# A change to a kernel

A Trainium2 kernel in raw Bass. Each change is traced through the code before it is run; then its result is given, and at the end why.

## The inputs

From the reference program:

~~~python
kernel_name = 'mk_prb_d2_jaxref_r8_d4d57d'
~~~

The reference program's inputs, by name, type and shape:

~~~text
L0_attn_X: float32 [8, 256, 128]
L0_attn_ln_g: float32 [128]
L0_attn_ln_b: float32 [128]
L0_attn_W_up1: float32 [256, 128]
L0_attn_conv_w: float32 [256, 1, 4]
L0_attn_conv_b: float32 [256]
L0_attn_W_ll: float32 [288, 256]
L0_attn_b_ll: float32 [288]
L0_attn_A_log: float32 [256, 16]
L0_attn_W_up2: float32 [256, 128]
L0_attn_W_down: float32 [128, 256]
L0_attn_b_down: float32 [128]
L0_ffn_Wr: float32 [128, 8]
L0_ffn_W1: float32 [8, 128, 512]
L0_ffn_b1: float32 [8, 512]
L0_ffn_W2: float32 [8, 512, 128]
L0_ffn_b2: float32 [8, 128]
L1_attn_Wq: float32 [8, 16, 16]
L1_attn_Wk: float32 [8, 16, 16]
L1_attn_Wv: float32 [8, 16, 16]
L1_attn_W1: float32 [128, 128]
L1_attn_W2: float32 [128, 128]
L1_attn_gn_w: float32 [128]
L1_attn_gn_b: float32 [128]
L1_ffn_Wr: float32 [128, 16]
L1_ffn_br: float32 [16]
L1_ffn_W1: float32 [16, 128, 512]
L1_ffn_b1: float32 [16, 512]
L1_ffn_W2: float32 [16, 512, 128]
L1_ffn_b2: float32 [16, 128]
~~~

## The kernel

This version passes the check below. Parts that the changes do not touch are left out, as marked.

~~~python
from contextlib import ExitStack
import concourse.bass as bass
from concourse import mybir
F32 = mybir.dt.float32
BF16 = mybir.dt.bfloat16
I32 = mybir.dt.int32
U32 = mybir.dt.uint32
ALU = mybir.AluOpType
ACT = mybir.ActivationFunctionType
AX = mybir.AxisListType
P = 128
NB, L = 8, 256
T = NB * L
NT = T // P
CH = 512
NC = T // CH
DI, N, K = 256, 16, 4
NH2 = DI // P
LP = L + K
HID = 512
HC = HID // P
E0, KTOP = 8, (T * 2) // 8
E1 = 16
SLOTT = 48
SLOTS = SLOTT * P
YLAG = 6
LAG = 3
HEADS, HD = 8, 16
SC = 384
# ... lines 30 to 32 left out
PB = HID + P
# ... lines 34 to 52 left out
def layer_pair(nc, x, cf, mask_d, bits_i, bits_f, cols, conv_t, w_up1, w_up2, w_ll, a_log, a_log_t, w_down,
               wr0, w1_0, w2_0, b2_0, wq, wk, wv, wg, wo, wr1, br1, w1_1, w2_1, b_1, out):
    ctx = ExitStack()
    with ctx:
        def sb(name, shape, dt=F32):
            return ctx.enter_context(nc.sbuf_tensor(name, shape, dt))
        def sem(name):
            return ctx.enter_context(nc.semaphore(name))
        bank = [ctx.enter_context(nc.psum_tensor(f"bank{i}", [P, 512], F32)) for i in range(8)]
        acc = sb("acc", [P, NT, P])
        xnw = sb("xnw", [P, NT, ROW1])
        xn = xnw[:, :, 0:P]
        xnT = sb("xnT", [P, T])
        hbuf = sb("hbuf", [P, 2, HC, CH])
# ... lines 67 to 69 left out
        xm = sb("xm", [P, NH2, T])
        gate = sb("gate", [P, NH2, T])
        delta = sb("delta", [P, NH2, T])
# ... lines 73 to 81 left out
        bcur = sb("bcur", [N, 2, L])
        ccur = sb("ccur", [N, 2, L])
# ... lines 84 to 90 left out
        ident = sb("ident", [P, P])
# ... lines 92 to 98 left out
        onesb = sb("onesb", [P, P], BF16)
# ... lines 100 to 114 left out
        sc = sb("sc", [P, NT, E1])
# ... lines 116 to 118 left out
        bis = early[:, 0:3 * ROUNDS * E0].bitcast(I32).rearrange("p (r c e) -> p r c e", c=3, e=E0)
# ... lines 120 to 124 left out
        thr = sb("thr", [P, E0], I32)
        cand = sb("cand", [P, 3, E0], I32)
        inc = sb("inc", [P, 3, E0], I32)
# ... lines 128 to 134 left out
        posi, quoi, modi = (early[:, 2560 + 128 * k:2688 + 128 * k].bitcast(I32) for k in range(3))
# ... lines 136 to 140 left out
        idx = zf[:, 896:896 + 4 * E0].bitcast(I32)
# ... lines 142 to 144 left out
        xmf = xm[:, :, :].rearrange("p h t -> p (h t)")
# ... lines 146 to 149 left out
        rows = nc.dram_tensor("token_rows", [T, ROW], F32, kind="Internal").ap()
        moe = nc.dram_tensor("expert_sums", [T, P], F32, kind="Internal").ap()
        latef = delta[:, :, :].rearrange("p h t -> p (h t)")
        maskd = latef[:, 0:HEADS * SC].rearrange("p (h c) -> p h c", h=HEADS)
        centre = latef[:, HEADS * SC:HEADS * SC + P]
        average = latef[:, HEADS * SC + P:HEADS * SC + 2 * P]
        zs = z2p[:, :, :].rearrange("p b l -> p (b l)")
        wqs, wks, wvs, wgs, wos = (zs[:, k * P:(k + 1) * P] for k in (0, 1, 2, 4, 5))
        wr1s = zs[:, 3 * P:3 * P + E1]
        wvr = zs[:, 2 * P:3 * P + E1]
        br1s = zs[:, 6 * P:6 * P + E1]
        w1r = bd[:, :, :, :, :].rearrange("p a c n t -> p (a c n t)")[:, 0:E1 * HID].rearrange("p (e h) -> p e h", e=E1)
        w2r = arena[:, :].rearrange("p (e c d) -> p e c d", e=E1, c=HC)
        w1f = w1b[:, :, :].rearrange("p a h -> p (a h)")
        w2f = w2b[:, :, :, :].rearrange("p a c d -> p (a c d)")
# ... lines 165 to 186 stand in the diff
        vm = [v.rearrange("p (t h d) -> p t h d", t=2, h=HEADS) for v in vmf]
        pbuf = hbuf[:, 1, :, 0:SC]
        vtok = gate[:, 1, :].rearrange("p (t d) -> p t d", t=NT)
# ... lines 190 to 196 stand in the diff
                 "cb_ready m_ready m_evac yg_ready dn_ready dn_evac "
# ... lines 198 to 205 stand in the diff
        def expert_steps(stages):
            for s in range(E0 + 3):
                for lag, f in stages:
                    if 0 <= s - lag < E0:
                        f(s - lag)
        Z2_BANK = (4, 5, 6, 1)
        def slot_steps(eng, stages):
            def step(t, u):
                for lag, f in stages:
                    k = t - lag
                    if not isinstance(k, int) or 0 <= k < SLOTT:
                        f(k, (u - lag) % 8)
            for t in range(8):
                step(t, t)
            with eng.Fori(0, SLOTT // 8 - 1) as i:
                for u in range(8):
                    step(i * 8 + (8 + u), u)
            for t in range(SLOTT, SLOTT + 5):
                step(t, t % 8)
        def later(k, n):
            return not isinstance(k, int) or k >= n
        dve_at = {}
        @block.vector
        def _(dve):
# ... lines 230 to 233 left out
            def norm_stats(source, nth, q):
# ... lines 235 to 240 left out
                link(V.tensor_scalar(bn[:, 4 * q:4 * q + 4, 8], bn[:, 4 * q:4 * q + 4, 7], EPS, None, ALU.add))
                dve_at[nth, q] = link.n
            def normalize(dst, source, nth, q):
                dve.wait_ge(S["norm_root"], 4 * nth + q + 1)
                link(V.reciprocal(bn[:, 4 * q:4 * q + 4, 10], bn[:, 4 * q:4 * q + 4, 9]))
                for t in range(4 * q, 4 * q + 4):
                    link.more(V.tensor_scalar(dst[:, t, :], source[:, t, :], bn[:, t, 6:7], bn[:, t, 10:11],
                                              ALU.subtract, ALU.mult))
                dve.wait_ge(S["dve_link"], link.n)
                dve.sem_inc(S["norm_ready"], 1)
            def normalize_by(q):
                dve.wait_ge(S["norm_root"], 4 + q + 1)
                t = slice(4 * q, 4 * q + 4)
# ... lines 254 to 269 left out
            dve.sem_inc(S["dve_done"], 2)
# ... lines 271 to 291 left out
            with dve.Fori(0, ROUNDS // 4) as j:
                link.loop(j, 28)
                for r in range(4):
# ... lines 295 to 299 left out
                    dve.sem_inc(S["cnt_in"], 1)
# ... lines 301 to 310 left out
            dve.sem_inc(S["cnt_in"], 1)
# ... lines 312 to 314 left out
            dve.sem_inc(S["cnt_in"], 1)
            link(V.tensor_scalar(need[:, :], cnt[:, 0, :], -1.0, float(KTOP), ALU.mult, ALU.add))
            dve.wait_ge(S["cnt_out"], ROUNDS + 2)
            def part(c):
# ... lines 319 to 323 left out
            def rounded(c):
                dve.wait_ge(S["exp_r"], c + 1)
                V.tensor_scalar(rests[c], exps[c], 1.0, -1.0, ALU.add, ALU.add).then_inc(S["w_less_1"], 1)
# ... lines 327 to 345 left out
            dve.sem_inc(S["cnt_in"], 1)
            link(V.tensor_tensor(gts[:, :, :], choice, s0, ALU.mult))
            dve.sem_inc(S["gates_ready"], 1)
# ... lines 349 to 397 left out
            def finish(b, par):
# ... lines 399 to 405 left out
                dve.sem_inc(S["y_free"], 1)
                V.tensor_tensor(yg[:, par, :, :], yg[:, par, :, :], gate[:, :, bass.ds(b * L, L)], ALU.mult).then_inc(S["yg_ready"], 1)
            def main(b, par):
                for s in range(16):
# ... lines 410 to 412 left out
                    for r in range(2):
                        m = V.tensor_tensor_scan(zb[:, s % 8, r, :], bank[s % 4][:, r * L:(r + 1) * L], abar[:, s % 8, r, :],
                                                 0.0, ALU.add, ALU.mult)
# ... lines 416 to 418 left out
                    elif later(b, 1):
                        mult(b - 1, 15)
                    if s == 4 and later(b, 1):
# ... lines 422 to 431 left out
            dve.sem_inc(S["dve_done"], 1)
            for q in range(4):
                dve.wait_ge(S["pe_done"], q + 2)
                t = acc[:, 4 * q:4 * q + 4, :].rearrange("p t d -> p (t d)")
                V.tensor_tensor(t, t, bank[q % 2][:, :], ALU.add).then_inc(S["dve_done"], 1)
# ... lines 437 to 441 left out
            def indices(e):
                dve.wait_ge(S["cp_ready"], e + 1)
                pair = bank[7][:, 0:8].rearrange("p (q c) -> p q c", c=2)
                link(V.tensor_reduce(idxf, pair, AX.X, ALU.add))
                V.tensor_copy(idx[:, 4 * e:4 * e + 4], idxf).then_inc(S["id_ready"], 1)
            def gated(e):
# ... lines 448 to 451 left out
                link(V.tensor_tensor(y, bank[4 + e % 2][:, :].rearrange("p (q d) -> p q d", q=4),
                                     b2b[:, e % 2, None, :].broadcast_to([P, 4, P]), ALU.add))
                V.tensor_tensor(y, y, xg[:, e % 4, :, P + e:P + e + 1].broadcast_to([P, 4, P]), ALU.mult).then_inc(S["ye_ready"], 1)
            expert_steps(((0, one_hot), (0, indices), (3, gated)))
            dve.sem_inc(S["layer0"], 1)
            def layer0_sum(q):
                dve.wait_ge(S[f"moe_in{q}"], 16)
                link(V.tensor_tensor(acc[:, 4 * q:4 * q + 4, :], acc[:, 4 * q:4 * q + 4, :], xn[:, 4 * q:4 * q + 4, :], ALU.add))
            for q in range(5):
                if q < 4:
                    layer0_sum(q)
                    norm_stats(acc, 2, q)
# ... lines 464 to 469 stand in the diff
            link(V.tensor_tensor(sc[:, :, :], sc[:, :, :], br1s[:, None, :].broadcast_to([P, NT, E1]), ALU.add))
            softmax_less_max(E1, "act_link", 6, sc[:, :, :], "smax1")
            oh = [zs[:, 1024 + 256 * w:1280 + 256 * w].rearrange("p (t e) -> p t e", t=NT) for w in range(2)]
            pre = [zs[:, 1536 + 256 * w:1792 + 256 * w].rearrange("p (t e) -> p t e", t=NT) for w in range(2)]
            ek = selb[:, :, :].rearrange("p n m -> p (n m)").bitcast(F32)[:, 0:SLOTT * E1].rearrange("p (k e) -> p k e", e=E1)
            within = bank[5][:, 0:NT * E1].rearrange("p (t e) -> p t e", t=NT)
            total = bank[5][:, NT * E1:2 * NT * E1].rearrange("p (t e) -> p t e", t=NT)
            def best(half):
# ... lines 478 to 484 left out
            def chosen(w):
                link(V.tensor_copy(ixf[:, w, :], ix8[:, :, w]))
                link(V.tensor_tensor(oh[w], iota_e[:, None, :].broadcast_to([P, NT, E1]),
                                     ixf[:, w, :, None].broadcast_to([P, NT, E1]), ALU.is_equal))
            def either():
                link(V.tensor_tensor(mkb[:, :, :], oh[0], oh[1], ALU.add))
                dve.sem_inc(S["dve_done"], 1)
# ... lines 492 to 495 left out
            def double(cur, d):
                link(V.tensor_copy(pre[1 - cur][:, 0:d, :], pre[cur][:, 0:d, :]))
                link(V.tensor_tensor(pre[1 - cur][:, d:NT, :], pre[cur][:, d:NT, :], pre[cur][:, 0:NT - d, :], ALU.add))
            ti = inc8[:, 0, :]
            def tiles():
                link(V.tensor_tensor(esm[:, 0, :], pre[0][:, NT - 1, :], total[:, NT - 1, :], ALU.add))
                link(V.tensor_scalar(ti, esm[:, 0, :], float(P - 1), None, ALU.add))
# ... lines 503 to 505 left out
            def tile_sums():
                link(V.tensor_tensor_scan(esm[:, 3, :], esm[:, 2, :], esm[:, 1, :], 0.0, ALU.mult, ALU.add))
                link(V.tensor_tensor(esm[:, 4, :], esm[:, 3, :], esm[:, 1, :], ALU.subtract))
                link(V.tensor_scalar(esm[:, 4, :], esm[:, 4, :], float(P), None, ALU.mult))
            def slot_numbers():
                link(V.tensor_tensor(pre[0], pre[0], within, ALU.add))
                link(V.tensor_tensor(pre[0], pre[0], esm[:, 4, None, :].broadcast_to([P, NT, E1]), ALU.add))
            def slots(w):
                link(V.tensor_tensor(oh[w], oh[w], pre[0], ALU.mult))
                link(V.tensor_reduce(ixf[:, w, :], oh[w], AX.X, ALU.add))
                link(V.tensor_copy(slot[:, w, :], ixf[:, w, :]))
            def tile_experts():
                link(V.tensor_tensor(ek, iota_k[:, :, None].broadcast_to([P, SLOTT, E1]),
                                     esm[:, 3, None, :].broadcast_to([P, SLOTT, E1]), ALU.is_ge))
            def tile_experts2():
                link(V.tensor_reduce(ekf[:, :], ek, AX.X, ALU.add))
                link(V.tensor_scalar(eidx[:, :], ekf[:, :], float(E1 - 1), None, ALU.min))
                dve.sem_inc(S["dve_done"], 1)
            def route(b, h):
# ... lines 525 to 544 left out
                if b == 2:
# ... lines 546 to 557 left out
                    if h == 7:
                        dve.sem_inc(S["dve_done"], 1)
# ... lines 560 to 562 left out
            def decay(b, h):
                dve.wait_ge(S["s_ready"], b * 8 + (h + 1))
                dve.wait_ge(S["pm_free"], b * 8 + (h + 5))
                V.tensor_tensor(pbuf[:, h % 4, :], bank[h % 4][:, 0:SC], maskd[:, h, :], ALU.mult).then_inc(S["pm_ready"], 1)
            for b in range(4):
                for h in range(HEADS):
                    decay(b, h)
                    route(b, h)
            with dve.Fori(0, NB - 4) as i:
                for h in range(HEADS):
                    decay(i + 4, h)
            dve.sem_inc(S["dve_done"], 1)
            for q in range(4):
                o = slice(q * CH, (q + 1) * CH)
                rt = hbuf[:, 1, 2 + q % 2, :]
                dve.wait_ge(S["gate_sb"], q + 1)
                link.more(V.tensor_scalar(oT[:, o], oT[:, o], colv[:, C_GB:C_GB + 1], None, ALU.add))
                dve.wait_ge(S["groot"], q + 1)
                link(V.reciprocal(rt, rt))
                link(V.tensor_tensor(rt, bank[q][:, :], rt, ALU.mult))
                V.scalar_tensor_tensor(out=oT[:, o], in0=rt, scalar=colv[:, C_GW:C_GW + 1], in1=oT[:, o],
                                       op0=ALU.mult, op1=ALU.add).then_inc(S["dve_done"], 1)
            for q in range(4):
# ... lines 586 to 602 stand in the diff
            for q in range(4):
                sp.dma_start(acc[:, 4 * q:4 * q + 4, :], xv[:, 4 * q:4 * q + 4, :]).then_inc(S[f"ld_x{q}"], 16)
            sp.dma_start(ident[:, :], cf[:, 0:P]).then_inc(S["ld_i"], 16)
            sp.dma_start(wr0s[:, :], wr0).then_inc(S["ld_r"], 16)
            for dst, src in ((bis[:, :, :, :], bits_i), (bfs[:, :, :, :], bits_f)):
                sp.dma_start(dst, src).then_inc(S["ld_s"], 16)
            for dst, src in ((colv[:, :], cols), (cfs[:, :], cf[:, P:P + 514]),
                             (abar[:, 0:4, :, :].rearrange("p a b l -> p (a b l)"), cf[:, P + 514:])):
                sp.dma_start(dst, src).then_inc(S["ld_c"], 16)
            for k in range(K):
                sp.dma_start(convb[:, k, :], conv_t[k, :].partition_broadcast(P)).then_inc(S["ld_w"], 16)
            for dst, src in ((wup1, w_up1), (wup2, w_up2),
# ... lines 615 to 618 left out
                sp.dma_start(dst, src).then_inc(S["ld_w"], 16)
            def weights1(e):
                if e > 1:
                    sp.wait_ge(S["u_ready"], (e - 1) * HC)
                sp.dma_start(w1b[:, e % 2, :], w1_0[e, :, :]).then_inc(S[f"w1_in{e % 2}"], 16)
            def weights2(e):
                if e > 1:
                    sp.wait_ge(S["ye_ready"], e - 1)
                for dst, src in ((w2b[:, e % 2, :, :].rearrange("p c d -> p (c d)"), w2_0[e, :, :]),
                                 (b2b[:, e % 2, :], b2_0[e, :].partition_broadcast(P))):
                    sp.dma_start(dst, src).then_inc(S[f"w2_in{e % 2}"], 16)
# ... lines 630 to 632 left out
            sp.wait_ge(S["norm_ready"], 4)
            sp.dma_start(rows.rearrange("(t p) r -> p t r", p=P)[:, :, 0:P], xn[:, :, :]).then_inc(S["rows_x"], 16)
            sp.wait_ge(S["gates_ready"], 1)
            sp.dma_start(rows.rearrange("(t p) r -> p t r", p=P)[:, :, P:ROW], gts[:, :, :]).then_inc(S["rows_g"], 16)
            sp.wait_ge(S["dve_done"], 7)
            for dst, src in ((latef[:, 0:HEADS * SC + 2 * P], mask_d), (wqs, wq), (wks, wk), (wvs, wv), (wgs, wg), (wos, wo),
                             (wr1s, wr1), (br1s, br1[0, :].partition_broadcast(P))):
                sp.dma_start(dst, src).then_inc(S["ld_late"], 16)
            def resident(q):
                e = slice(4 * q, 4 * q + 4)
                sp.dma_start(w1r[:, e, :], w1_1.rearrange("e p h -> p e h")[:, e, :]).then_inc(S["ld_w1"], 16)
                sp.dma_start(w2r[:, e, :, :].rearrange("p e c d -> p e (c d)"),
                             w2_1.rearrange("e p h -> p e h")[:, e, :]).then_inc(S["ld_w1"], 16)
# ... lines 646 to 649 left out
                weights2(e)
                if e < 6:
                    resident(e - 2)
            sp.wait_ge(S["added"], 64 * E0)
            for q in range(4):
                sp.dma_start(xn[:, 4 * q:4 * q + 4, :], moe.rearrange("(t p) d -> p t d", p=P)[:, 4 * q:4 * q + 4, :]
                             ).then_inc(S[f"moe_in{q}"], 16)
            sp.wait_ge(S["layer0"], 1)
            sp.dma_start(bias1, b_1).then_inc(S["ld_b"], 16)
# ... lines 659 to 682 stand in the diff
            pe.wait_ge(S["ld_i"], 16)
            def transpose_norm(src, ready, first, quarters=range(4)):
                for q in quarters:
                    pe.wait_ge(S["norm_ready"], ready + q + 1)
                    for r in range(4):
                        m = pe.transpose(bank[first + q][:, r * P:(r + 1) * P], src[:, 4 * q + r, :], ident[:, :])
                    m.then_inc(S["ps_ready"], 1)
            for q in range(5):
                if q < 4:
                    transpose_norm(xn, 0, 0, (q,))
# ... lines 693 to 699 left out
            z2 = hbuf[:, 0, :, :].rearrange("p c (q d) -> p (c q) d", d=P)
            for q in range(4):
                pe.wait_ge(S["norm2_ready"], q + 1)
                for r in range(4):
                    m = pe.transpose(bank[Z2_BANK[q]][:, r * P:(r + 1) * P], z2[:, 4 * q + r, :], ident[:, :])
# ... lines 705 to 708 left out
            def count(i):
                pe.wait_ge(S["cnt_in"], i + 1)
                pe.matmul(bank[5][:, 0:3 * P], onesb[:, :], cmp3[:, :, :, :].rearrange("p c t e -> p (c t e)"),
                          start=True, stop=True).then_inc(S["cnt_out"], 1)
            def count_ties(k):
                pe.wait_ge(S["cnt_in"], ROUNDS + 1 + k)
                if k == 0:
                    pe.matmul(bank[5][:, 0:P], onesb[:, :], cmpb, start=True, stop=True).then_inc(S["cnt_out"], 1)
                else:
                    of = eqb[:, :, :] if k == 1 else chb
                    pe.matmul(bank[5][:, 0:P], onesb[:, :], of, start=True, stop=True)
                    pe.matmul(bank[6][:, 0:P], ltri[:, :], of, start=True, stop=True).then_inc(S["cnt_out"], 1)
            with pe.Fori(0, NC) as j:
                for q in range(4):
                    pe.wait_ge(S["psd_free"], j * 4 + q + 1)
                    h = q % 2
                    if q < 2:
                        for k in range(K):
                            if q * K + k in (0, 2, 5, 7):
                                count(j * 4 + (0, 2, 5, 7).index(q * K + k))
                            m = pe.matmul(bank[q][:, :], wconv[:, k, h * P:(h + 1) * P],
                                          z2p[:, bass.ds(j * 2, 2), k:k + L], start=(k == 0), stop=(k == K - 1))
                    else:
                        m = pe.matmul(bank[q][:, :], wup2[:, h * P:(h + 1) * P],
                                      z2p[:, bass.ds(j * 2, 2), K - 1:K - 1 + L], start=True, stop=True)
# ... lines 734 to 760 left out
            def pro2(b, par):
                pe.wait_ge(S["pro_xe"], b + 1)
                pe.sem_inc(S["pe_past"], 1)
# ... lines 764 to 771 left out
            def down(b, par, last):
# ... lines 773 to 840 left out
            for q in range(4):
                pe.wait_ge(S["dve_done"], 3 if q < 2 else 2 + q)
# ... lines 843 to 862 left out
            def up0(e):
                pe.wait_ge(S[f"w1_in{e % 2}"], 16 * (e // 2 + 1))
                pe.wait_ge(S["xg_sb"], e + 1)
                for c in range(HC):
                    if e:
                        pe.wait_ge(S["h_ready"], (e - 1) * HC + c + 1)
                    else:
                        pe.wait_ge(S["dve_done"], 7)
                    pe.matmul(bank[c][:, :], w1b[:, e % 2, c * P:(c + 1) * P], xgT[:, e % 2, :], start=True, stop=True
                              ).then_inc(S["u_ready"], 1)
            def down0(e):
                pe.wait_ge(S[f"w2_in{e % 2}"], 32 * (e // 2 + 1))
                pe.wait_ge(S["h_ready"], (e + 1) * HC)
# ... lines 876 to 895 left out
            def choices():
                pe.wait_ge(S["dve_done"], 9)
# ... lines 898 to 900 left out
            def project(b, par):
                if not (isinstance(b, int) and b == 0):
                    pe.wait_ge(S["qk_sb"], b)
                pe.sem_inc(S["pe_past"], 1)
# ... lines 905 to 914 left out
            def retain(b, par, h):
# ... lines 916 to 920 left out
                pe.matmul(o[:, P:L], vm[par][:, 1, h, :], pbuf[:, h % 4, L:SC], start=False, stop=(h == HEADS - 1),
                          skip_group_check=True).then_inc(S["pm_free"], 1)
            def attend(b, par, more):
                for h in range(HEADS):
# ... lines 925 to 940 left out
            for h in range(5, HEADS):
# ... lines 942 to 948 left out
            def variance(q):
# ... lines 950 to 952 left out
                pe.matmul(bank[4 + q % 2][:, :], average, hbuf[:, 1, q % 2, :], start=True, stop=True).then_inc(S["gv_ready"], 1)
# ... lines 954 to 956 left out
                pe.matmul(bank[q][:, :], centre, retT[:, q * CH:(q + 1) * CH], start=True, stop=True).then_inc(S["gc_ready"], 1)
            gate_in(2)
            gate_in(3)
            for q in range(4):
                variance(q)
            for q in range(4):
                pe.wait_ge(S["dve_done"], 13 + q)
                for r in range(4):
                    t = 4 * q + r
# ... lines 966 to 973 stand in the diff
                pe.wait_ge(S[f"xs_in{u}"], (k - u) * 2 + 16)
# ... lines 975 to 1011 stand in the diff
            def norm_root(nth, q):
                act.wait_ge(S["dve_link"], dve_at[nth, q])
                nc.scalar.activation(bn[:, 4 * q:4 * q + 4, 9], bn[:, 4 * q:4 * q + 4, 8], ACT.Sqrt).then_inc(S["norm_root"], 1)
            def turned_out(q, first):
                act.wait_ge(S["ps_ready"], first + q + 1)
                nc.scalar.activation(xnT[:, q * CH:(q + 1) * CH], bank[q][:, :], ACT.Copy).then_inc(S["ps_free"], 1)
            def turned2_out(q):
                act.wait_ge(S["ps_ready"], 4 + q + 1)
                nc.scalar.activation(z2p[:, 2 * q:2 * q + 2, K - 1:K - 1 + L], bank[Z2_BANK[q]][:, :].rearrange("p (b l) -> p b l", b=2),
                                     ACT.Identity, scale=colv[:, C_LNG:C_LNG + 1], bias=colv[:, C_LNB:C_LNB + 1]
                                     ).then_inc(S["ps_free"], 1)
            def second_norm(q):
                act.wait_ge(S["shift_ready"], q + 1)
                for t in range(4 * q, 4 * q + 4):
                    m = nc.scalar.activation(z2[:, t, :], xn[:, t, :], ACT.Identity, scale=bn[:, t, 10:11], bias=bn[:, t, 11:12])
                m.then_inc(S["norm2_ready"], 1)
            z2 = hbuf[:, 0, :, :].rearrange("p c (q d) -> p (c q) d", d=P)
# ... lines 1029 to 1040 left out
            link.more(nc.scalar.activation(onesb[:, :], ones_f, ACT.Copy))
            link(nc.scalar.activation(ltri[:, :], cfs[:, 257:385], ACT.Copy))
# ... lines 1043 to 1049 left out
            link.more(nc.scalar.activation(selb[:, :, :].rearrange("p n m -> p (n m)"),
                                           abar[:, 0:4, :, :].rearrange("p a b l -> p (a b l)"), ACT.Copy))
            with act.Fori(0, NC) as j:
                for q in range(4):
                    h = q % 2
                    act.wait_ge(S["psd_ready"], j * 4 + q + 1)
                    act.sem_inc(S["act_past"], 1)
                    if q < 2:
                        nc.scalar.activation(xm[:, h, bass.ts(j, CH)], bank[q][:, :], ACT.Silu,
                                             bias=colv[:, C_CB + h:C_CB + h + 1]).then_inc(S["psd_free"], 1)
                    else:
                        nc.scalar.activation(gate[:, h, bass.ts(j, CH)], bank[q][:, :], ACT.Silu).then_inc(S["psd_free"], 1)
# ... lines 1062 to 1069 left out
            def pro_a(b, par):
# ... lines 1071 to 1075 left out
                nc.scalar.activation(xT[:, par, :, :].rearrange("p c d -> p (c d)"), bank[6][:, :], ACT.Copy).then_inc(S["ee"], 1)
# ... lines 1077 to 1081 left out
                nc.scalar.activation(csp[0:N, par, :], ccur[:, par, :], ACT.Copy).then_inc(S["pro_xe"], 1)
                act.wait_ge(S["pro_xe"], b + 1)
                act.sem_inc(S["csp_hi"], 1)
            def pro_b(b, par):
# ... lines 1086 to 1091 left out
                nc.scalar.activation(csp[32:32 + N, par, :], cres[:, 0, :], ACT.Copy).then_inc(S["csp_mid"], 1)
                act.wait_ge(S["csp_r2"], b + 1)
                nc.scalar.activation(csp[64:64 + N, par, :], cres[:, 1, :], ACT.Copy).then_inc(S["csp_lo"], 1)
# ... lines 1095 to 1101 left out
            def down_a(b, par):
                act.wait_ge(S["dn_ready"], b + 3)
                act.sem_inc(S["act_past"], 1)
                nc.scalar.activation(ymt[:, bass.ds(b * L, L)], bank[6][:, 0:L], ACT.Identity,
                                     bias=colv[:, C_DN:C_DN + 1]).then_inc(S["dn_evac"], 1)
            def main(b, par, more):
                for s in range(16):
                    n2, h = s // 2, s % 2
                    act.wait_ge(S["ab_free"], b * 16 + s + 1)
                    act.sem_inc(S["act_past"], 1)
# ... lines 1112 to 1128 left out
            for c in range(8):
                nc.scalar.activation(logs[c], exps[c], ACT.Ln, bias=1.0).then_inc(S["ln_r"], 1)
            pro_b(0, 0)
            pro_c(0, 0)
            act.wait_ge(S["dve_link"], dve_at["delta"])
# ... lines 1134 to 1142 left out
            def gelus(e):
                if e > 1:
                    act.wait_ge(S["d_ready"], e - 1)
                for c in range(HC):
                    act.wait_ge(S["u_ready"], e * HC + c + 1)
# ... lines 1148 to 1150 left out
            def rows_out(e):
                act.wait_ge(S["xg_ps"], e + 1)
                if e > 1:
                    act.wait_ge(S["u_ready"], (e - 1) * HC)
                nc.scalar.activation(xgT[:, e % 2, :], bank[6][:, :], ACT.Copy).then_inc(S["xg_sb"], 1)
# ... lines 1156 to 1160 left out
            for k in range(6):
                act.wait_ge(S["pe_done"], 6 + k)
                t = slice(3 * k, min(3 * k + 3, NT))
                o = bank[k][:, 0:(t.stop - t.start) * (P + E1)].rearrange("p (t c) -> p t c", c=P + E1)
                nc.scalar.activation(vtok[:, t, :], o[:, :, 0:P], ACT.Copy)
                m = nc.scalar.activation(sc[:, t, :], o[:, :, P:P + E1], ACT.Copy)
            m.then_inc(S["act_link"], 1)
            def qk_out(b, par):
# ... lines 1169 to 1171 left out
                act.sem_inc(S["act_past"], 1)
                nc.scalar.activation(kT[:, par, :], bank[4][:, L:2 * L], ACT.Copy)
                for h in range(HEADS):
                    nc.scalar.activation(qm[:, par, h, :], bank[4][:, 0:L], ACT.Copy, scale=colv[:, C_HEAD + h:C_HEAD + h + 1])
                v4 = vtok[:, bass.ds(b * 2, 2), :].rearrange("p t (h d) -> p t h d", h=HEADS)
                out4 = vmf[par].rearrange("p (t r) -> p t r", t=2)
                step = P + HD
                nc.scalar.activation(out4[:, :, 0:7 * step].rearrange("p t (h r) -> p t h r", r=step)[:, :, :, 0:HD],
                                     v4[:, :, 0:7, :], ACT.Copy)
                nc.scalar.activation(out4[:, :, 7 * step:7 * step + HD], v4[:, :, 7, :], ACT.Copy).then_inc(S["qk_sb"], 1)
            def ret_out(b, par):
                act.wait_ge(S["pm_free"], b * 8 + 16)
                act.sem_inc(S["act_past"], 1)
                nc.scalar.activation(retT[:, bass.ds(b * L, L)], bank[6 + par][:, 0:L], ACT.Copy).then_inc(S["r_free"], 1)
# ... lines 1186 to 1200 left out
            def square(q):
# ... lines 1202 to 1204 left out
                nc.scalar.activation(hbuf[:, 1, q % 2, :], bank[q][:, :], ACT.Square).then_inc(S["gsq_ready"], 1)
            def root(q):
                act.wait_ge(S["gv_ready"], q + 1)
                if q > 1:
                    act.wait_ge(S["dve_done"], 11 + q)
                nc.scalar.activation(hbuf[:, 1, 2 + q % 2, :], bank[4 + q % 2][:, :], ACT.Sqrt, bias=colv[:, C_EPS:C_EPS + 1]
                                     ).then_inc(S["groot"], 1)
            square(0)
            square(1)
            for q in range(4):
# ... lines 1215 to 1231 stand in the diff
            for name, n in (("psd_free", 4), ("ab_free", 8), ("p_ready", 2), ("y_free", 1), ("p_free", 8), ("dn_evac", 1), ("dn_ready", 2),
                            ("pm_free", 8), ("pm_ready", 4),
                            ("r_free", 2)):
                pool.sem_inc(S[name], n)
            link(nc.gpsimd.memset(z2p[:, :, 0:K - 1], 0.0))
# ... lines 1237 to 1243 stand in the diff
                                ).then_inc(S["moe_zero"], 16)
            pool.wait_ge(S["ld_w"], 10 * 16)
            for k in range(K):
                m = nc.gpsimd.tensor_tensor(wconv[:, k, :], wup1, convb[:, k, :], ALU.mult)
            m.then_inc(S["wconv_ready"], 1)
            pool.wait_ge(S["norm_ready"], 4)
            nc.gpsimd.tensor_tensor(acc[:, :, :], acc[:, :, :], xn[:, :, :], ALU.add).then_inc(S["sum_ready"], 1)
            pool.wait_ge(S["psd_free"], 4 + 4 * NC)
            pool.wait_ge(S["scattered"], 16)
            pool.wait_ge(S["moe_zero"], 16)
            def pro_x(b, par):
                if not (isinstance(b, int) and b < 2):
                    pool.wait_ge(S["pro_x"], b - 1)
                pool.sem_inc(S["pool_past"], 1)
                nc.gpsimd.tensor_copy(xcur[:, par, :, :], xm[:, :, bass.ds(b * L, L)]).then_inc(S["xcur_ready"], 1)
            def pro_c(b, par):
# ... lines 1260 to 1262 left out
                nc.gpsimd.tensor_tensor(cres[:, 0, :], ccur[:, par, :], csp[0:N, par, :], ALU.subtract).then_inc(S["csp_r"], 1)
                if not (isinstance(b, int) and b == 0):
                    pool.wait_ge(S["m_ready"], b)
                nc.gpsimd.tensor_tensor(cb[:, par, :], ccur[:, par, :], bcur[:, par, :], ALU.mult).then_inc(S["cb_ready"], 1)
            def pro_m(b, par):
                pool.wait_ge(S["csp_mid"], b + 1)
                pool.sem_inc(S["pool_past"], 1)
                nc.gpsimd.tensor_copy(cmid[:, :], cres[:, 0, :]).then_inc(S["pool_link"], 1)
                pool.wait_ge(S["pool_link"], b + link.n + 1)
                nc.gpsimd.tensor_tensor(cres[:, 1, :], cres[:, 0, :], cmid[:, :], ALU.subtract).then_inc(S["csp_r2"], 1)
            def pro_bd(b, par, n2):
# ... lines 1274 to 1277 left out
                n = slice(2 * n2, 2 * n2 + 2)
# ... lines 1279 to 1282 left out
            def main(b, par, more):
                for s in range(16):
                    pool.wait_ge(S["p_ready"], b * 16 + s + 3)
                    nc.gpsimd.tensor_tensor(zb[:, s % 8, 0, :], zb[:, s % 8, 0, :], zb[:, s % 8, 1, :], ALU.add
# ... lines 1287 to 1300 left out
            for c in range(8):
                pool.wait_ge(S["w_less_1"], c + 1)
                nc.gpsimd.tensor_tensor(rests[c], rests[c], exps[c], ALU.subtract).then_inc(S["rest_ready"], 1)
# ... lines 1304 to 1315 left out
            def gather(e):
# ... lines 1317 to 1319 left out
                for q in range(4):
                    nc.gpsimd.indirect_dma_start(
                        out=xg[:, e % 4, q, :], out_offset=None, in_=rows,
                        in_offset=bass.IndirectOffsetOnAxis(ap=idx[:, 4 * e + q:4 * e + q + 1], axis=0)
                        ).then_inc(S[f"xg_in{e % 4}"], 16)
            def add(e):
# ... lines 1326 to 1328 left out
                for q in range(4):
                    nc.gpsimd.indirect_dma_start(
                        out=moe, out_offset=bass.IndirectOffsetOnAxis(ap=idx[:, 4 * e + q:4 * e + q + 1], axis=0),
                        in_=ye[:, e % 2, q, :], in_offset=None, compute_op=ALU.add).then_inc(S["added"], 16)
            expert_steps(((0, gather), (3, add)))
            pool.wait_ge(S["added"], 64 * E0)
            for v in vmf:
                m = nc.gpsimd.memset(v, 0.0)
            m.then_inc(S["vm_zero"], 1)
# ... lines 1338 to 1345 stand in the diff
            pool.sem_inc(S["b_split"], 1)
            pool.wait_ge(S["scattered"], 16)
# ... lines 1348 to 1368 stand in the diff
    from concourse.bass_utils import run_bass_kernel_spmd as run
    a = {k: np.asarray(v) for k, v in inputs.items()}
    f = np.float32
    r = np.arange(P)
    ident = np.eye(P, dtype=f)
    bid = np.zeros((P, P + 1), f)
    bid[r, r] = 1
    bid[r, r + 1] = -1
    sel = np.zeros((P, N, P), f)
    for part in range(3):
        sel[32 * part + np.arange(N), np.arange(N), :] = 1
    cf = np.concatenate([ident, bid, np.ones((P, P), f), np.triu(np.ones((P, P), f), 1),
                         np.tile(np.arange(P, dtype=f), (P, 1)), np.arange(P, dtype=f)[:, None], sel.reshape(P, -1)], axis=1)
    gam = (1.0 - np.exp(np.linspace(np.log(1.0 / 512.0), np.log(1.0 / 32.0), HEADS))).astype(f)
    diff = np.arange(L)[None, :] - np.arange(L)[:, None]
    dec = np.where(diff >= 0, gam[:, None, None] ** np.where(diff >= 0, diff, 0).astype(f), 0).astype(f)
    head = np.repeat(np.eye(HEADS, dtype=f), HD, axis=0)
    average = (head @ head.T / HD).astype(f)
    mask = np.concatenate([np.concatenate([dec[:, 0:P, :], dec[:, P:L, P:L]], axis=2).transpose(1, 0, 2).reshape(P, -1),
                           ident - average, average], axis=1)
# ... lines 1389 to 1391 left out
    z = lambda v, n: np.ascontiguousarray(v.reshape(n, P).T)
    col = np.zeros((P, 44 + HEADS), f)
# ... lines 1394 to 1400 left out
    col[:, 9:41] = z(a["L0_ffn_b1"], E0 * HC)
# ... lines 1402 to 1405 left out
    def blocks(w):
        o = np.zeros((P, P), f)
        for h in range(HEADS):
            o[h * HD:(h + 1) * HD, h * HD:(h + 1) * HD] = w[h]
        return o
    down = lambda w, e: w.reshape(e, HC, P, P).transpose(0, 2, 1, 3).reshape(e, P, HC * P)
    arrays = dict(
        x=a["L0_attn_X"].reshape(T, P), cf=cf, mask_d=mask, bits_i=rounds((1, 2, 3)).astype(np.int32), bits_f=rounds((1, 3, 1)).astype(f),
        cols=col, conv_t=a["L0_attn_conv_w"].reshape(DI, K).T,
        w_up1=a["L0_attn_W_up1"].T, w_up2=a["L0_attn_W_up2"].T, w_ll=a["L0_attn_W_ll"].T, a_log=a["L0_attn_A_log"],
        a_log_t=a["L0_attn_A_log"].T, w_down=a["L0_attn_W_down"].T, wr0=a["L0_ffn_Wr"], w1_0=a["L0_ffn_W1"],
        w2_0=down(a["L0_ffn_W2"], E0), b2_0=a["L0_ffn_b2"], wq=blocks(a["L1_attn_Wq"]), wk=blocks(a["L1_attn_Wk"]),
        wv=blocks(a["L1_attn_Wv"]), wg=a["L1_attn_W1"], wo=a["L1_attn_W2"], wr1=a["L1_ffn_Wr"], br1=a["L1_ffn_br"].reshape(1, E1),
# ... lines 1419 to 1428 left out
~~~

## The check

Each version is built for the chip and then run in the instruction-level simulator with its race detector on. The run must end, and the outputs must be finite and agree with the reference within bounds. A version can fail by a data race, a semaphore race, a deadlock, NaN or inf, wrong values, a read of memory that it has not written, or a refusal by the build. The simulator fills memory that was never written with NaN and refuses most reads of bytes that still belong to an earlier tile.

## Change 1, to the kernel above

~~~diff
--- before.py
+++ after.py
@@ -165,22 +165,27 @@
         xs = xnT[:, 0:8 * ROW1].rearrange("p (k r) -> p k r", k=8)
         ys = w1f[:, 4 * P:8 * P].rearrange("p (k d) -> p k d", k=4)
         xsT = sb("xsT", [P, 2, P])
-        hs = hbuf[:, 0, :, :].rearrange("p (a b) t -> p a (b t)", a=2)[:, :, 0:HID]
+        w1s = xm[:, 0, 0:2 * HID].rearrange("p (a h) -> p a h", a=2)
+        b1t = xm[:, 1, 0:E1 * HC].rearrange("p (e c) -> p e c", e=E1)
+        b1s = xm[:, 1, E1 * HC:E1 * HC + 2 * HC].rearrange("p (a c) -> p a c", a=2)
+        yw = [xn, zs[:, 0:NT * P].rearrange("p (t d) -> p t d", t=NT)]
         hT = hbuf[:, 1, :, :].rearrange("p (a b) t -> p a (b t)", a=2)[:, :, 0:HID]
         bias1 = w2f[0:E1, 0:PB]
-        bhi = w2f[0:E1, PB:PB + PB // 2].bitcast(BF16)
-        bres = latef[0:E1, HEADS * SC + 2 * P:HEADS * SC + 2 * P + PB]
-        bmid = bcur[:, :, :].rearrange("n a l -> n (a l)")[:, 0:PB // 2].bitcast(BF16)
-        blo = ccur[:, :, :].rearrange("n a l -> n (a l)")[:, 0:PB // 2].bitcast(BF16)
-        b1p = delta[0:3, :, :].rearrange("p h t -> p (h t)").bitcast(BF16).rearrange("p (e h) -> p e h", e=E1)
+        bias2 = bias1[:, HID:PB]
+        bhi = w2f[0:E1, PB:PB + P // 2].bitcast(BF16)
+        bres = latef[0:E1, HEADS * SC + 2 * P:HEADS * SC + 3 * P]
+        bmid = bcur[:, :, :].rearrange("n a l -> n (a l)")[:, 0:P // 2].bitcast(BF16)
+        blo = ccur[:, :, :].rearrange("n a l -> n (a l)")[:, 0:P // 2].bitcast(BF16)
         b2p = zbuf[0:3, 0:2, :, :].rearrange("p a b l -> p (a b l)").bitcast(BF16).rearrange("p (e d) -> p e d", e=E1)
         inc8 = sb("inc8", [P, 1, E1], I32)
         ekf = sb("ekf", [P, SLOTT])
         mkb = sb("mkb", [P, NT, E1], BF16)
         slot = sb("slot", [P, 2, NT], I32)
+        tok2 = sb("tok2", [P, NT], I32)
         eidx = sb("eidx", [P, SLOTT], I32)
         esm = sb("esm", [P, 5, E1])
         xd = nc.dram_tensor("slots_in", [SLOTS, ROW1], F32, kind="Internal").ap()
+        yd = nc.dram_tensor("pair_rows", [2 * T, P], F32, kind="Internal").ap()
         kT = w1f[:, 0:2 * L].rearrange("p (a l) -> p a l", a=2)
         qm = xm[:, :, :].rearrange("p a (h l) -> p a h l", h=HEADS)
         vmf = [zf, gate[:, 0, :]]
@@ -190,7 +195,7 @@
         oT = gate[:, 1, :]
         retT = hbuf[:, 0, :, :].rearrange("p c t -> p (c t)")
         C_LNG, C_LNB, C_CB, C_BD, C_BB, C_BC, C_DN, C_B10, C_GW, C_GB, C_EPS, C_HEAD = 0, 1, 2, 4, 6, 7, 8, 9, 41, 42, 43, 44
-        names = ("act_past pe_past pool_past "
+        names = ("act_past dve_past pe_past pool_past "
                  "ld_x0 ld_x1 ld_x2 ld_x3 ld_i ld_r ld_s sum_ready norm_ready norm_root shift_ready norm2_ready ld_c ld_w ld_late pe_done dve_done wconv_ready act_link dve_link pool_link "
                  "ps_ready ps_free psd_ready psd_free ab_ready ab_free dw_ready cbc_ready p_ready q_ready p_free "
                  "y_free xcur_ready rest_ready w_less_1 sp_ps sp_free pro_x pro_xe pro_bt pro_bte bd_ready csp_hi csp_r csp_mid csp_r2 csp_lo "
@@ -198,8 +203,8 @@
                  "u_ready h_ready d_ready w1_in0 w1_in1 w2_in0 w2_in1 layer0 rows_x gates_ready rows_g moe_zero hot_ready cp_ready id_ready "
                  "xg_in0 xg_in1 xg_in2 xg_in3 xg_ps xg_sb ye_ready added moe_in0 moe_in1 moe_in2 moe_in3 "
                  "ee abs_r exp_r sm_exp ln_r cnt_in cnt_out "
-                 "ld_w1 ld_b ld_bp b_split scattered xs_in0 xs_in1 xs_in2 xs_in3 xs_in4 xs_in5 xs_in6 xs_in7 xT_ps xT_sb h_ps h_sb hT_ps hT_sb y_ps y_sb "
-                 "sum_out added1 "
+                 "ld_w1 ld_b ld_bp b_split scattered xs_in0 xs_in1 xs_in2 xs_in3 xs_in4 xs_in5 xs_in6 xs_in7 xT_ps xT_sb up_lo up_hi hT_lo hT_hi w1_sb b1_ps b1_sb y_ps y_sb "
+                 "y_row0 y_row1 y_row2 y_row3 pair_in0 pair_in1 pair_in2 pair_in3 all_sum sum_out "
                  "qk_ps qk_sb s_ready pm_ready pm_free r_free vm_zero gc_ready gsq_ready gv_ready groot gate_ps gate_sb").split()
         S = {n: sem(n) for n in names}
         block = ctx.enter_context(nc.Block())
@@ -464,6 +469,7 @@
                 if q:
                     normalize(xn, acc, 2, q - 1)
             link(V.tensor_scalar(xnw[:, :, P].bitcast(I32), iota_e, float(P), own_p, ALU.mult, ALU.add))
+            link(V.tensor_scalar(tok2[:, :], xnw[:, :, P].bitcast(I32), float(T), None, ALU.add))
             dve.sem_inc(S["dve_done"], 1)
             dve.wait_ge(S["act_link"], 6)
             dve.wait_ge(S["ld_late"], 8 * 16)
@@ -586,17 +592,36 @@
                 dve.wait_ge(S["pe_done"], 13 + q)
                 t = acc[:, 4 * q:4 * q + 4, :].rearrange("p t d -> p (t d)")
                 V.tensor_tensor(t, t, bank[q][:, :], ALU.add).then_inc(S["dve_done"], 1)
-            def h_out(k, u):
-                dve.wait_ge(S["hT_ps"], k + 1)
+            dve.wait_ge(S["b1_sb"], 1)
+            dve.wait_ge(S["ld_w1"], 8 * 16)
+            def expert_weights(k, u):
+                e = dve.value_load(eidx[0:1, bass.ds(k, 1)], min_val=0, max_val=E1 - 1)
+                if later(k, 2):
+                    dve.wait_ge(S["hT_lo"], k - 1)
+                    dve.wait_ge(S["hT_hi"], k - 1)
+                dve.sem_inc(S["dve_past"], 1)
+                V.tensor_copy(w1s[:, u % 2, :], w1r[:, bass.ds(e, 1), :].rearrange("p e h -> p (e h)"))
+                V.tensor_copy(b1s[:, u % 2, :], b1t[:, bass.ds(e, 1), :].rearrange("p e c -> p (e c)")).then_inc(S["w1_sb"], 1)
+            def relu_hi(k, u):
+                dve.wait_ge(S["up_hi"], k + 1)
                 if later(k, 2):
                     dve.wait_ge(S["y_ps"], k - 1)
-                V.tensor_copy(hT[:, u % 2, :], bank[2 + u % 2][:, :]).then_inc(S["hT_sb"], 1)
+                dve.wait_ge(S["w1_sb"], k + 1)
+                for c in (2, 3):
+                    m = V.tensor_scalar(hT[:, u % 2, c * P:(c + 1) * P], bank[2 * (u % 2) + 1][:, (c - 2) * P:(c - 1) * P],
+                                        b1s[:, u % 2, c:c + 1], 0.0, ALU.add, ALU.max)
+                m.then_inc(S["hT_hi"], 1)
             def y_out(k, u):
                 dve.wait_ge(S["y_ps"], k + 1)
                 if later(k, 4):
-                    dve.wait_ge(S["added1"], k * 16 - 48)
+                    dve.wait_ge(S[f"y_row{u % 4}"], (k - u) * 4 + 16 * (u // 4))
                 V.tensor_scalar(ys[:, u % 4, :], bank[6 + u % 2][:, 0:P], xs[:, u, P + 1:P + 2], None, ALU.mult).then_inc(S["y_sb"], 1)
-            slot_steps(dve, ((2, h_out), (LAG, y_out)))
+            slot_steps(dve, ((0, expert_weights), (1, relu_hi), (2, y_out)))
+            for q in range(4):
+                dve.wait_ge(S[f"pair_in{q}"], 32)
+                t = slice(4 * q, 4 * q + 4)
+                link(V.tensor_tensor(acc[:, t, :], acc[:, t, :], yw[0][:, t, :], ALU.add))
+                V.tensor_tensor(acc[:, t, :], acc[:, t, :], yw[1][:, t, :], ALU.add).then_inc(S["all_sum"], 1)
         @block.sync
         def _(sp):
             xv = x.rearrange("(t p) d -> p t d", p=P)
@@ -659,24 +684,29 @@
             sp.wait_ge(S["b_split"], 1)
             sp.wait_ge(S["gv_ready"], 4)
             for part, src in enumerate((bhi, bmid, blo)):
-                sp.dma_start(b1p[part:part + 1, :, :], src[:, 0:HID]).then_inc(S["ld_bp"], 16)
-                sp.dma_start(b2p[part:part + 1, :, :], src[:, HID:PB]).then_inc(S["ld_bp"], 16)
+                sp.dma_start(b2p[part:part + 1, :, :], src).then_inc(S["ld_bp"], 16)
             sp.wait_ge(S["scattered"], 33 * 16)
             sp.wait_ge(S["gate_ps"], 4)
             def load(k, u):
                 if not isinstance(k, int):
-                    sp.wait_ge(S["added1"], k * 16 - 112)
+                    sp.wait_ge(S[f"y_row{u % 4}"], (k - u) * 4 - 16 + 16 * (u // 4))
                 sp.dma_start(xs[:, u, :], xd[bass.ds(k * P, P), :]).then_inc(S[f"xs_in{u}"], 16)
             for u in range(8):
                 load(u, u)
-            for q in range(4):
-                sp.wait_ge(S["dve_done"], 17 + q)
-                sp.dma_start(out.rearrange("(t p) d -> p t d", p=P)[:, 4 * q:4 * q + 4, :], acc[:, 4 * q:4 * q + 4, :]
-                             ).then_inc(S["sum_out"], 16)
             with sp.Fori(0, SLOTT // 8 - 1) as i:
                 for u in range(8):
                     load(i * 8 + (8 + u), u)
-            sp.wait_ge(S["added1"], SLOTT * 16)
+            for u in range(4):
+                sp.wait_ge(S[f"y_row{u}"], SLOTT // 4 * 16)
+            for q in range(4):
+                for w in range(2):
+                    sp.dma_start(yw[w][:, 4 * q:4 * q + 4, :],
+                                 yd[w * T:(w + 1) * T, :].rearrange("(t p) d -> p t d", p=P)[:, 4 * q:4 * q + 4, :]
+                                 ).then_inc(S[f"pair_in{q}"], 16)
+            for q in range(4):
+                sp.wait_ge(S["all_sum"], q + 1)
+                sp.dma_start(out.rearrange("(t p) d -> p t d", p=P)[:, 4 * q:4 * q + 4, :], acc[:, 4 * q:4 * q + 4, :]
+                             ).then_inc(S["sum_out"], 16)
             sp.wait_ge(S["sum_out"], 64)
         @block.tensor
         def _(pe):
@@ -966,8 +996,13 @@
                     m = pe.matmul(bank[q][:, r * P:(r + 1) * P], oT[:, t * P:(t + 1) * P], wos, start=True, stop=True)
                 m.then_inc(S["pe_done"], 1)
             pe.wait_ge(S["dve_done"], 20)
+            pe.wait_ge(S["ld_b"], 16)
+            for c in range(HC):
+                m = pe.transpose(bank[0][:, c * E1:(c + 1) * E1], bias1[:, c * P:(c + 1) * P], ident[0:E1, 0:E1])
+            m.then_inc(S["b1_ps"], 1)
+            pe.wait_ge(S["b1_sb"], 1)
             pe.wait_ge(S["ld_w1"], 8 * 16)
-            pe.wait_ge(S["ld_bp"], 6 * 16)
+            pe.wait_ge(S["ld_bp"], 3 * 16)
             def expert(k):
                 return pe.value_load(eidx[0:1, bass.ds(k, 1)], min_val=0, max_val=E1 - 1)
             def turn_x(k, u):
@@ -975,37 +1010,30 @@
                 if later(k, 2):
                     pe.wait_ge(S["xT_sb"], k - 1)
                 pe.transpose(bank[4 + u % 2][:, 0:P], xs[:, u, 0:P], ident[:, :]).then_inc(S["xT_ps"], 1)
-            held = {}
-            def fetch(k, u):
-                held["up"] = expert(k)
             def up(k, u):
-                e = held["up"]
+                pe.wait_ge(S["w1_sb"], k + 1)
                 if later(k, 2):
-                    pe.wait_ge(S["h_sb"], k - 1)
+                    pe.wait_ge(S["hT_lo"], k - 1)
+                    pe.wait_ge(S["hT_hi"], k - 1)
                 pe.wait_ge(S["xT_sb"], k + 1)
-                pe.sem_inc(S["pe_past"], 1)
-                pe.matmul(bank[u % 2][:, :], onesb[0:3, :], b1p[:, bass.ds(e, 1), :], start=True, stop=False)
-                pe.matmul(bank[u % 2][:, :], xsT[:, u % 2, :], w1r[:, bass.ds(e, 1), :], start=False, stop=True
-                          ).then_inc(S["h_ps"], 1)
-            def turn_h(k, u):
-                pe.wait_ge(S["h_sb"], k + 1)
-                if later(k, 2):
-                    pe.wait_ge(S["hT_sb"], k - 1)
                 for c in range(HC):
-                    m = pe.transpose(bank[2 + u % 2][:, c * P:(c + 1) * P], hs[:, u % 2, c * P:(c + 1) * P], ident[:, :])
-                m.then_inc(S["hT_ps"], 1)
+                    m = pe.matmul(bank[2 * (u % 2) + c // 2][:, c % 2 * P:(c % 2 + 1) * P], w1s[:, u % 2, c * P:(c + 1) * P],
+                                  xsT[:, u % 2, :], start=True, stop=True)
+                    if c % 2:
+                        m.then_inc(S["up_hi" if c > 1 else "up_lo"], 1)
             def down(k, u):
                 e = expert(k)
                 if later(k, 2):
                     pe.wait_ge(S["y_sb"], k - 1)
-                pe.wait_ge(S["hT_sb"], k + 1)
+                pe.wait_ge(S["hT_lo"], k + 1)
+                pe.wait_ge(S["hT_hi"], k + 1)
                 pe.sem_inc(S["pe_past"], 1)
                 pe.matmul(bank[6 + u % 2][:, 0:P], onesb[0:3, :], b2p[:, bass.ds(e, 1), :], start=True, stop=False)
                 for c in range(HC):
                     m = pe.matmul(bank[6 + u % 2][:, 0:P], hT[:, u % 2, c * P:(c + 1) * P], w2r[:, bass.ds(e, 1), c, :],
                                   start=False, stop=(c == HC - 1))
                 m.then_inc(S["y_ps"], 1)
-            slot_steps(pe, ((1, fetch), (0, turn_x), (1, up), (2, turn_h), (LAG, down)))
+            slot_steps(pe, ((0, turn_x), (1, up), (2, down)))
         @block.scalar
         def _(act):
             link = Chain(act, S["act_link"])
@@ -1215,17 +1243,24 @@
                 root(q)
                 if q < 2:
                     square(q + 2)
+            act.wait_ge(S["b1_ps"], 1)
+            nc.scalar.activation(b1t.rearrange("p e c -> p c e"), bank[0][:, 0:HC * E1].rearrange("p (c e) -> p c e", c=HC), ACT.Copy
+                                 ).then_inc(S["b1_sb"], 1)
             def x_out(k, u):
                 act.wait_ge(S["xT_ps"], k + 1)
                 if later(k, 2):
-                    act.wait_ge(S["h_ps"], k - 1)
+                    act.wait_ge(S["up_hi"], k - 1)
                 nc.scalar.activation(xsT[:, u % 2, :], bank[4 + u % 2][:, 0:P], ACT.Copy).then_inc(S["xT_sb"], 1)
-            def relu(k, u):
-                act.wait_ge(S["h_ps"], k + 1)
+            def relu_lo(k, u):
+                act.wait_ge(S["up_lo"], k + 1)
                 if later(k, 2):
-                    act.wait_ge(S["hT_ps"], k - 1)
-                nc.scalar.activation(hs[:, u % 2, :], bank[u % 2][:, :], ACT.Relu).then_inc(S["h_sb"], 1)
-            slot_steps(act, ((0, x_out), (1, relu)))
+                    act.wait_ge(S["y_ps"], k - 1)
+                act.wait_ge(S["w1_sb"], k + 1)
+                for c in (0, 1):
+                    m = nc.scalar.activation(hT[:, u % 2, c * P:(c + 1) * P], bank[2 * (u % 2)][:, c * P:(c + 1) * P], ACT.Relu,
+                                             bias=b1s[:, u % 2, c:c + 1])
+                m.then_inc(S["hT_lo"], 1)
+            slot_steps(act, ((0, x_out), (1, relu_lo)))
         @block.gpsimd
         def _(pool):
             link = Chain(pool, S["pool_link"])
@@ -1237,7 +1272,7 @@
             link(nc.gpsimd.memset(csp[:, :, :], 0.0))
             blank = bd[:, 0, 0, :, :].rearrange("p n t -> p (n t)")
             link(nc.gpsimd.memset(blank[:, 0:ROW1], 0.0))
-            link(nc.gpsimd.memset(blank[:, P:P + 1].bitcast(I32), T))
+            link(nc.gpsimd.memset(blank[:, P:P + 1].bitcast(I32), 2 * T))
             nc.gpsimd.dma_start(xd.rearrange("(p k) d -> p k d", p=P), blank[:, None, 0:ROW1].broadcast_to([P, SLOTT, ROW1])
                                 ).then_inc(S["scattered"], 16)
             nc.gpsimd.dma_start(moe.rearrange("(p k) d -> p k d", p=P), blank[:, None, 0:P].broadcast_to([P, NT, P])
@@ -1338,8 +1373,8 @@
             pool.wait_ge(S["ld_b"], 16)
             pool.wait_ge(S["dve_done"], 10)
             link.n = link.n + NB
-            link(nc.gpsimd.tensor_copy(bhi, bias1))
-            link(nc.gpsimd.tensor_tensor(bres, bias1, bhi, ALU.subtract))
+            link(nc.gpsimd.tensor_copy(bhi, bias2))
+            link(nc.gpsimd.tensor_tensor(bres, bias2, bhi, ALU.subtract))
             link(nc.gpsimd.tensor_copy(bmid, bres))
             link(nc.gpsimd.tensor_tensor(bres, bres, bmid, ALU.subtract))
             link(nc.gpsimd.tensor_copy(blo, bres))
@@ -1348,21 +1383,20 @@
             for w in range(2):
                 pool.wait_ge(S["scattered"], (1 + w * NT) * 16)
                 link(nc.gpsimd.tensor_copy(xnw[:, :, P + 1], mx8[:, :, w]))
+                if w:
+                    link(nc.gpsimd.tensor_copy(xnw[:, :, P].bitcast(I32), tok2[:, :]))
                 for t in range(NT):
                     nc.gpsimd.indirect_dma_start(
                         out=xd, out_offset=bass.IndirectOffsetOnAxis(ap=slot[:, w, t:t + 1], axis=0),
                         in_=xnw[:, t, :], in_offset=None).then_inc(S["scattered"], 16)
-            def add1(k, u):
+            def rows_out(k, u):
                 pool.wait_ge(S["y_sb"], k + 1)
-                if later(k, 1):
-                    pool.wait_ge(S["added1"], k * 16)
                 pool.sem_inc(S["pool_past"], 1)
                 nc.gpsimd.indirect_dma_start(
-                    out=out, out_offset=bass.IndirectOffsetOnAxis(ap=xs[:, u, P:P + 1].bitcast(I32), axis=0),
-                    in_=ys[:, u % 4, :], in_offset=None, compute_op=ALU.add, bounds_check=T - 1, oob_is_err=False
-                    ).then_inc(S["added1"], 16)
-            pool.wait_ge(S["sum_out"], 64)
-            slot_steps(pool, ((4, add1),))
+                    out=yd, out_offset=bass.IndirectOffsetOnAxis(ap=xs[:, u, P:P + 1].bitcast(I32), axis=0),
+                    in_=ys[:, u % 4, :], in_offset=None, bounds_check=2 * T - 1, oob_is_err=False
+                    ).then_inc(S[f"y_row{u % 4}"], 16)
+            slot_steps(pool, ((2, rows_out),))
 def kernel(**inputs):
     import numpy as np
     import concourse.bacc as bacc
~~~

### Trace

1. Hunks in order.
 - Views: `w1s` = xm[:,0,0:1024], `b1t` = xm[:,1,0:64], `b1s` = xm[:,1,64:72], `yw` = xn and zs[:,0:2048]. `hs` and `b1p` go. The bias split shrinks to `bias2` (128 columns). `tok2` (64 B per partition) and DRAM `yd` [4096,128] are new.
 - Semaphores: `dve_past`, `up_lo/hi`, `hT_lo/hi`, `w1_sb`, `b1_ps/sb`, `y_row0-3`, `pair_in0-3`, `all_sum` in; `h_ps/sb`, `hT_ps/sb`, `added1` out.
 - DVE: writes `tok2`, copies expert weights, does half of the relu, scales y, adds the pairs at the end.
 - SP: 3 bias DMAs, new reuse waits, pair loads, then the output.
 - PE: b1 transposes in bank 0, `up` now makes hT directly in banks 0-3, `down` at lag 2.
 - ACT: `b1t` copy, `relu_lo`.
 - Pool: padding id 2T, `tok2` copy for w=1, plain scatter `rows_out` to `yd`.

2. Shapes of the views. z2p has 8*260 = 2080 columns, so 2048 fit. `bhi` is 64 fp32 = 128 bf16 and matches `bias2`. `bres` spans latef 3328:3456 of 4096. `bmid` and `blo` are 64 fp32 words of 512. The source of `b2p[part:part+1]` is [16,128], the shape that the old slice gave. Three DMAs make 48, and PE waits `3 * 16`.

3. Does `b1t` or `w1s` overwrite a live `qm`? PE reads qm in attention, then waits `dve_done` 20 and posts `b1_ps`. ACT writes b1t only after that, and DVE writes w1s only after `b1_sb`. PE matmuls complete in program order by the Trainium skill's TensorE page, so the old reads are over.

4. b1 layout. The first 512 columns of `bias1` are transposed in four pieces to bank 0 columns c*16+e. ACT reads (c e) and writes `b1t` as p c e, so b1t[p,e,c] = b1[e, c*128+p]. PE waits `ld_b` 16 first, DVE finished with bank 0 by dve_done 20, and PE waits `b1_sb` before `up` writes bank 0 again.

5. `up` arithmetic: lhsT is w1s [d, hid chunk], rhs is xsT [d, token], so the bank holds [hid, token]. The bias per partition is b1s[:, u%2, c]. `down` uses hT chunk c as lhsT and w2r[:, e, c, :], giving [token, d]. Each bank receives two groups with start=True, both closed by themselves, in disjoint columns; nothing accumulates, so clearing the bits loses nothing.

6. Bank conflicts. Even k uses banks 0 (ACT) and 1 (DVE), odd k uses 2 and 3. `up_lo` fires after c=1, the last write to the ACT bank; `up_hi` after c=3. `up(k)` waits hT_lo and hT_hi at k-1, which are the evacuations of k-2. Banks 4/5 wait `xT_sb` k-1, banks 6/7 wait `y_sb` k-1. No pair of engines meets in one bank.

7. Is w1s/b1s reused too soon? At k=2 `expert_weights` waits hT_lo>=1 and hT_hi>=1. The first implies c=0,1 and ACT's bias read for k=0; the second implies c=2,3 and DVE's bias read. Both halves of the readers are covered. In the other direction `w1_sb` >= k+1 stands in `up`, `relu_lo` and `relu_hi`, the last also covering DVE's own read after write. The increment sits on the second copy, in a strict FIFO engine.

8. xsT: `x_out(k)` waits `up_hi` k-1, the last matmul of k-2. hT: both relus wait `y_ps` k-1, so down(k-2) is over. The ACT half writes into hbuf[:,1], where squares and roots were; PE had passed them and DVE had reached dve_done 20 before any `up`.

9. Deadlock? Step t of DVE: weights(t) needs relu_lo(t-2) and relu_hi(t-2), both of step t-1. relu_hi(t-1) needs up(t-1), PE step t, which needs w1_sb >= t from DVE step t-1. y_out(t-2) needs down(t-2), PE step t, which needs hT_hi >= t-1, again DVE step t-1. ACT step t needs turn_x(t), first in PE step t, and up(t-1), which needs x_out(t-1). At t=0 only weights(0), turn_x(0) and x_out(0) run. At t=49 the last are down(47), y_out(47) and Pool's rows_out(47). No cycle.

10. y_row counts. y_out(4): u=4, (4-4)*4+16 = 16, row 0 done. y_out(8): u=0, 32 = rows 0 and 4. y_out(47): u=7, 40*4+16 = 176 = 11 rows, k=3..43. load(8): 32-16 = 16; load(12): 32-16+16 = 32, rows 0 and 4; load(47): 160-16+16 = 160 = 10 rows, k=3..39. All right.

11. Could two in-flight DMAs fill one y_row count? The DMA of k+4 waits y_sb k+5, and y_out(k+4) waited for the full count of k. Hence one DMA at a time per semaphore. The end waits 12*16 on each of four, 48 in all.

12. Are `yd` writes disjoint and complete? The id is t*128+p for w=0. `tok2` adds T, exact in fp32 below 2^24. Pool rewrites column P only after `scattered` >= 17*16, when the blank fill and all 16 w=0 scatters have landed, and both copies are linked before the w=1 scatters. Each id occurs once. Padding is 4096 against bound 4095 and is dropped. 4096 pairs plus at most 16*127 = 6128 rows fit 6144, so every `yd` row is written. Unordered scatters therefore touch different rows, and the add chain is no longer needed for accumulation.

13. `tok2` reads the id column just written; `link` comes between. Pool waits dve_done 10, later than that point. The body of `Chain` is left out; its printed uses order dependent pairs with it.

14. The removed `sum_out` wait guarded adds into `out`. Now `out` is written once, by SP after `all_sum` q+1. Pair loads come after every y_row, and `scattered` 33*16 was waited for, so xn and zs are dead: wos, oh and pre had their last reads before. `pair_in{q}` >= 32 is the full total of two DMAs. The two adds on acc have a link between them.

15. DVE `value_load` of eidx: DVE wrote it through `link`; `ld_w1` 8*16 is waited before w1r. The copies are fp32 in SBUF, the relu has one PSUM input, and Pool touches no PSUM. Net twelve more semaphores: by the printed names roughly 150 against the 256 of the Trainium skill, of which some are reserved. SBUF grows 64 B; the total cannot be formed.

16. No fault found. The riskiest access is the overwrite of w1s/b1s by DVE, closed by the waits on `hT_lo` and `hT_hi` at k-1; next comes the ring of ys, closed by `y_row{u % 4}`. What remains is the unseen builder limits on semaphores and space. The forecast is a pass.

Verdict before the run: it passes the check (chance of passing: 80 in 100).

### Result

The version passed the check. It also gave the right result on a Trainium2 chip.

## Why change 1 passed

A near version failed with a data race:

~~~text
RaceCondition: Single-core race (core 0)
WRITE(xm) without proper synchronization with prior op READ(xm) which is DVE instruction #1097, but this WRITE is only synchronized with DVE instructions through #1094.
Prior Instruction I-1936 : DVE TensorScalarPtr wait:S[w1_sb]>=1 out=[dt.float32@hbuf_set+2304:[[4096, 128], [1, 128]]] in=[dt.float32@bank1_set:[[512, 128], [1, 128]], dt.float32@xm_set+2114:[[4096, 128], [1, 1]], 0] op0=AluOpType.add reverse0=False op1=AluOpType.max reverse1=False apply_transpose=False is_tensor_scalar_addr=False is_scalar_tensor_tensor=False is_tensor_tensor_scan=False negate_second_output=False 
[cut]
~~~

From that version to this one:

~~~diff
--- before.py
+++ after.py
@@ -598,6 +598,6 @@
                 e = dve.value_load(eidx[0:1, bass.ds(k, 1)], min_val=0, max_val=E1 - 1)
                 if later(k, 2):
-                    dve.wait_ge(S["up_hi"], k - 1)
                     dve.wait_ge(S["hT_lo"], k - 1)
+                    dve.wait_ge(S["hT_hi"], k - 1)
                 dve.sem_inc(S["dve_past"], 1)
                 V.tensor_copy(w1s[:, u % 2, :], w1r[:, bass.ds(e, 1), :].rearrange("p e h -> p (e h)"))
~~~

The riskiest spot is the two-deep ring `w1s`/`b1s` in `xm`. `expert_weights(2)` refills parity 0, and the old contents of that parity have three readers: PE's `up(0)` on `w1s`, ACT's `relu_lo(0)`, and DVE's own `relu_hi(0)`. `hT_lo` ≥ k-1 closes the first half of PE's work and ACT's bias read. `hT_hi` ≥ k-1 closes the other half and DVE's bias read.

The near version waited for `up_hi` instead. That proves all four matmuls of k=0 complete, but says nothing about the DVE read that follows them. Its message names that pair: a TensorScalarPtr waiting `S[w1_sb]>=1`, reading bank1 and xm+2114. The offset is 2048+64+2, so `b1s` parity 0, c=2; the output hbuf+2304 is `hT` chunk 2. The unsynchronized WRITE(xm) is likely the `b1s` copy of k=2.

The rule comes from the message: the checker wants a completion wait even when reader and overwriter are both on DVE. The Trainium skill's VectorE page warns that the DRAIN does not make a same-engine read-after-write safe; it does not state this write-after-read case. The near version on a chip: not run.

The trace in hindsight. Step 7 decided it: it named "DVE's bias read" as what `hT_hi` covers, exactly the read in the near version's message. Step 15 is false in one count: "roughly 150" semaphores; the printed names give 139, and the net growth of twelve is right. Step 2 takes z2p's 2080 columns from an allocation that is left out, and step 13 leans on the unseen body of `Chain`. The recounts of steps 10 and 12 hold: 176 is 11 rows, 160 is 10 rows, and 4096+2032 is 6128. The pass settles the open doubt about builder limits on semaphores and space.

To carry over. When a change reuses a small ring buffer, list every reader of the old contents, the overwriting engine's own earlier instructions included, and match each with a wait from which this reader's completion follows: on its own semaphore, or on one raised by an engine that had waited for it, as `hT_lo` and `hT_hi` cover PE's matmuls here; a semaphore raised by the producer before it does not cover the read.
